# A change to a kernel

A Trainium2 kernel in raw Bass. Each change is traced through the code before it is run; then its result is given, and at the end why.

## The inputs

From the reference program:

~~~python
kernel_name = 'mk_macaron_d2_jaxref_r8_10a10f'
~~~

The reference program's inputs, by name, type and shape:

~~~text
L0_attn_x: float32 [8, 256, 128]
L0_attn_gamma: float32 [128]
L0_attn_beta: float32 [128]
L0_attn_W_in: float32 [128, 256]
L0_attn_conv_w: float32 [3, 1, 128]
L0_attn_conv_b: float32 [128]
L0_attn_W_xp: float32 [128, 64]
L0_attn_W_Bg: float32 [128, 16]
L0_attn_W_Cg: float32 [128, 16]
L0_attn_W_dt: float32 [64, 128]
L0_attn_b_dt: float32 [128]
L0_attn_W_Bp: float32 [16, 128]
L0_attn_W_Cp: float32 [16, 128]
L0_attn_A: float32 [128]
L0_attn_D_skip: float32 [128]
L0_attn_W_out: float32 [128, 128]
L0_ffn_Wr1: float32 [128, 32]
L0_ffn_br1: float32 [32]
L0_ffn_Wr2: float32 [32, 8]
L0_ffn_br2: float32 [8]
L0_ffn_Ws1: float32 [128, 512]
L0_ffn_bs1: float32 [512]
L0_ffn_Ws2: float32 [512, 128]
L0_ffn_bs2: float32 [128]
L0_ffn_We1: float32 [8, 128, 512]
L0_ffn_be1: float32 [8, 512]
L0_ffn_We2: float32 [8, 512, 128]
L0_ffn_be2: float32 [8, 128]
L1_attn_splat_positions: float32 [64, 128]
L1_attn_splat_log_scales: float32 [64]
L1_attn_splat_amplitudes: float32 [64]
L1_attn_Wv: float32 [128, 128]
L1_attn_Wo: float32 [128, 128]
L1_ffn_W_r: float32 [128, 128]
L1_ffn_W_k: float32 [128, 128]
L1_ffn_W_v: float32 [128, 128]
L1_ffn_mu_r: float32 [128]
L1_ffn_mu_k: float32 [128]
~~~

## The kernel

This version passes the check below. Parts that the changes do not touch are left out, as marked.

~~~python
import math
from contextlib import ExitStack
import concourse.bass as bass
from concourse import mybir
ALU = mybir.AluOpType
ACT = mybir.ActivationFunctionType
AX = mybir.AxisListType
F32 = mybir.dt.float32
F32R = mybir.dt.float32r
U32 = mybir.dt.uint32
P = 128
CHUNK = 512
TILES = CHUNK // P
SEQ = 256
SEQS = CHUNK // SEQ
EPS = 1e-5
EPS_ATTN = 1e-8
LOOKAHEAD = 3
# ... lines 19 to 29 left out
SA_A = ["T", "xb", "z", "dt", "B", "C", "out"]
SA_R = ["T", "k", "r", "v"]
SA_L = ["T", "xp", "Et", "MT", "B", "sum", "out"]
STEP = {
# ... lines 34 to 110 left out
    "pe r_key1": 31,
    "pe r_receptance1": 32,
    "pe r_value1": 34,
    "pool f_rstd": 8,
    "pool gate_exponent": 21,
# ... lines 116 to 121 stand in the diff
    "dve gate_logits": 20,
    "dve gate_top": 22,
    "dve gate_weights": 26,
    "dve gate_split": 34,
    "pe f_turn": 11,
    "pe f_router": 15,
    "pe f_logits": 19,
    "pe f_turn_w": 32,
    "pe bc": 1,
# ... lines 131 to 133 left out
def macaron_kernel(nc, d, out):
    x_in = d["L0_attn_x"]
    C = x_in.shape[2]
    N_TOK = x_in.shape[0] * x_in.shape[1]
    N_CHUNK = N_TOK // CHUNK
    E, _, I = d["L0_ffn_We1"].shape
    RH = d["L0_ffn_Wr1"].shape[1]
    Q = E + 1
    IT = I // P
    STEPS = Q * IT
    N_SLOT = 2 * N_CHUNK
    RK, DS = d["L0_attn_W_dt"].shape[0], d["L0_attn_W_Bp"].shape[0]
    S = d["L1_attn_splat_positions"].shape[0]
    assert C == P and x_in.shape[1] == SEQ and E == 8 and STEPS % Z_BANKS == 0 and STEPS % H_BUFS == 0
    with ExitStack() as ctx:
        def sb(name, shape, dt=F32):
            return ctx.enter_context(nc.sbuf_tensor(name, shape, dt))
        def sem(name):
            return ctx.enter_context(nc.semaphore(name))
        def bank(name):
            return ctx.enter_context(nc.psum_tensor(name, [P, CHUNK], F32))
        x = sb("x_res", [P, N_TOK])
        w1_raw = sb("w1_raw", [P, Q, I])
        w2_raw = sb("w2_raw", [P, Q, IT, C])
        w1_hi, w1_lo = sb("w1_hi", [P, Q, I], F32R), sb("w1_lo", [P, Q, I], F32R)
        w2_hi, w2_lo = sb("w2_hi", [P, Q, IT, C], F32R), sb("w2_lo", [P, Q, IT, C], F32R)
        ident = sb("ident", [P, P])
        f_stat, f_mv, f_rstd = sb("f_stat", [P, TILES, 6]), sb("f_mv", [P, TILES, 2]), sb("f_rstd", [P, TILES])
        f_xh = sb("f_xh", [P, CHUNK])
        xT_hi, xT_lo = sb("xT_hi", [P, 2, CHUNK], F32R), sb("xT_lo", [P, 2, CHUNK], F32R)
        h = [sb(f"h{i}", [P, CHUNK]) for i in range(H_BUFS)]
        h_hi = [sb(f"h_hi{i}", [P, CHUNK], F32R) for i in range(H_BUFS)]
        h_lo = [sb(f"h_lo{i}", [P, CHUNK], F32R) for i in range(H_BUFS)]
        acc = sb("acc", [P, CHUNK])
        weighted = [sb(f"weighted{i}", [P, CHUNK]) for i in range(2)]
        w_bc = [sb(f"w_bc{i}", [P, CHUNK]) for i in range(2)]
        wr1_raw = sb("wr1_raw", [P, P])
        wr1_hi, wr1_lo = sb("wr1_hi", [P, P], F32R), sb("wr1_lo", [P, P], F32R)
        wr2 = sb("wr2", [RH + 1, E])
        br1 = sb("br1", [RH, 1])
        r1 = sb("r1", [RH + 1, CHUNK])
        base_e, base_root_e = sb("base_e", [P, TILES, E]), sb("base_root_e", [P, TILES])
        lg_max, ex = sb("lg_max", [P, TILES]), sb("ex", [P, TILES, E])
        lg = sb("lg", [P, TILES, E])
        ex_sum, ex_rec = sb("ex_sum", [P, TILES]), sb("ex_rec", [P, TILES])
        gates, top = sb("gates", [P, TILES, E]), sb("top", [P, TILES, 8])
# ... lines 180 to 182 left out
        expert_no_i, expert_no = sb("expert_no_i", [P, E], mybir.dt.int32), sb("expert_no", [P, E])
        pick = [sb(f"pick{i}", [P, TILES, E]) for i in range(2)]
        pickw = [sb(f"pickw{i}", [P, TILES, E]) for i in range(2)]
        w_tok = sb("w_tok", [P, TILES, E])
        wT = sb("wT", [40, CHUNK], F32R)
        sel = sb("sel", [40, E, P], F32R)
        sel_raw = sb("sel_raw", [40, E, P])
        zero_row = sb("zero_row", [40, CHUNK])
        ROWS = IT * Q + Q + 11
        rows = sb("rows", [ROWS, P])
        cols = sb("cols", [P, ROWS])
        w_in = sb("w_in", [P, 2 * C])
        w_xp, w_bg, w_cg = sb("w_xp", [P, RK]), sb("w_bg", [P, DS]), sb("w_cg", [P, DS])
        w_dt, w_bp, w_cp = sb("w_dt", [RK, C]), sb("w_bp", [DS, C]), sb("w_cp", [DS, C])
        w_out = sb("w_out", [P, C])
# ... lines 198 to 205 left out
        pos_sq = sb("pos_sq", [S, P])
        nhalf_p2, logs, amp = sb("nhalf_p2", [S, 1]), sb("logs", [S, 1]), sb("amp", [S, 1])
        amp2, inv_s2 = sb("amp2", [S, 1]), sb("inv_s2", [S, 1])
# ... lines 209 to 213 left out
        assert I == CHUNK
        side = [w1_raw[:, q, :] for q in range(Q)] + [sb(f"side{i}", [P, CHUNK])[:, :] for i in range(3)]
# ... lines 216 to 226 left out
        row_loads = []
        r0 = 0
        for name, view, n in [
            ("bs1", d["L0_ffn_bs1"].rearrange("(a b) -> a b", b=P), IT),
            ("be1", d["L0_ffn_be1"].rearrange("e (a b) -> (e a) b", b=P), E * IT),
            ("bs2", d["L0_ffn_bs2"].rearrange("(a b) -> a b", b=P), 1),
            ("be2", d["L0_ffn_be2"], E),
# ... lines 234 to 242 left out
        ]:
            at[name] = r0
            row_loads.append((r0, n, view))
            r0 += n
        assert r0 == ROWS
        def col(name, i=0):
# ... lines 249 to 259 stand in the diff
        f_bn, f_stats, f_rstd_in, f_rstd_done, f_xh_done = (sem(n) for n in (
            "f_bn", "f_stats", "f_rstd_in", "f_rstd_done", "f_xh_done"))
        s_bn, s_stats, s_rstd_steps, s_rstd_done, s_xh_done = (sem(n) for n in (
            "s_bn", "s_stats", "s_rstd_steps", "s_rstd_done", "s_xh_done"))
        sf_written, sf_read = sem("sf_written"), sem("sf_read")
        sa_written, sa_read = sem("sa_written"), sem("sa_read")
        xT_hi_made, wT_hi_made = sem("xT_hi_made"), sem("wT_hi_made")
        gate_step, gate_exp, gate_ratio, gate_diff, gate_w = (sem(n) for n in (
            "gate_step", "gate_exp", "gate_ratio", "gate_diff", "gate_w"))
        z_ready, h_ready, hi_ready, lo_ready, y_step = (sem(n) for n in (
            "z_ready", "h_ready", "hi_ready", "lo_ready", "y_step"))
        y_read, acc_added, accT_ready = sem("y_read"), sem("acc_added"), sem("accT_ready")
        a_abs = sem("a_abs")
        a_res, a_mid, a_conv, a_act, a_soft, a_relu, a_delta, a_decay, a_drive, a_scan, a_y, a_gated = (sem(n) for n in (
            "a_res", "a_mid", "a_conv", "a_act", "a_soft", "a_relu", "a_delta", "a_decay", "a_drive",
            "a_scan", "a_y", "a_gated"))
        r_prev, r_mixed, r_sq, r_prod, r_done = (sem(n) for n in ("r_prev", "r_mixed", "r_sq", "r_prod", "r_done"))
        l_sq_done, l_exp, l_gs, l_rec = (sem(n) for n in ("l_sq_done", "l_exp", "l_gs", "l_rec"))
        stored = sem("stored")
        wait_carried = sem("wait_carried")
        def wait(eng, s, value):
            if not isinstance(value, int) or value > 0:
                eng.wait_ge(s, value)
        def wait_apart(eng, s, value):
            wait(eng, s, value)
            if not isinstance(value, int):
                eng.sem_inc(wait_carried, 1)
        def sf_at(s, use):
            if isinstance(s, int) and s == -1:
                return SF_PREP.index(use)
            order = SF_LAST if isinstance(s, int) and s == N_SLOT - 1 else SF_FULL
            return len(SF_FULL) * s + len(SF_PREP) + order.index(use)
        SA_A0 = len(SA_SETUP)
        SA_T0 = SA_A0 + N_CHUNK * len(SA_A)
# ... lines 294 to 302 left out
        def xs(c, t=None):
            if t is None:
                return x[:, bass.ds(c * CHUNK, CHUNK)]
            return x[:, bass.ds(c * CHUNK + t * P, P)]
        def tile(a, t):
            return a[:, t * P:(t + 1) * P]
        def prepared(s):
            return sf_at(s - 1, "T") + 1
        block = ctx.enter_context(nc.Block())
        def at_step(plan, k, *args):
# ... lines 313 to 345 stand in the diff
            (w_cp[:, :], d["L0_attn_W_Cp"]), (w_out[:, :], d["L0_attn_W_out"]),
            (ffn_raw[:, 0, :], d["L1_ffn_W_k"]), (ffn_raw[:, 1, :], d["L1_ffn_W_r"]),
            (ffn_raw[:, 2, :], d["L1_ffn_W_v"]), (ffn_raw[:, 3, :], d["L1_attn_Wv"]), (wo[:, :], d["L1_attn_Wo"]),
            (pos[:, :], d["L1_attn_splat_positions"]),
# ... lines 350 to 355 stand in the diff
            def const(ins):
                nonlocal made
                made += 1
                ins.then_inc(consts_made, 1)
                pool.wait_ge(consts_made, made)
            const(pool.memset(ident[:, :], 0.0))
            const(pool.affine_select(out=ident[:, :], in_=ident[:, :], compare_op=ALU.not_equal, fill=1.0, base=0,
                                     pattern=[[-1, P]], channel_multiplier=1))
            def late_consts():
                const(pool.memset(sel_raw[:, :, :], 0.0))
                for off in (0, 32):
                    const(pool.affine_select(out=sel_raw[:, :, :], in_=sel_raw[:, :, :], compare_op=ALU.not_equal,
                                             fill=1.0, base=-off, pattern=[[-1, E], [0, P]], channel_multiplier=1))
                const(pool.iota(expert_no_i[:, :], pattern=[[1, E]], base=0, channel_multiplier=0))
            def f_rstd_of(n):
                wait_apart(pool, f_stats, n + 1)
                pool.tensor_scalar(f_rstd[:, :], f_mv[:, :, 1], EPS, None, ALU.add).then_inc(f_rstd_in, 1)
# ... lines 373 to 378 left out
                wait(pool, gate_diff, n + 1)
                pool.tensor_tensor(ratio[:, :], base_root_e[:, :], diff[:, :], ALU.pow).then_inc(gate_ratio, 1)
            def add(s, q):
                wait(pool, y_read, s * (Q + 1) + q + 1)
# ... lines 383 to 389 stand in the diff
                n = j * 6
                wait_apart(pool, s_stats, j + 1)
                pool.tensor_scalar(s_r1[:, :], s_mv[:, :, 1], EPS, None, ALU.add).then_inc(s_rstd_steps, 1)
                wait(pool, s_rstd_steps, n + 1)
# ... lines 394 to 399 left out
                pool.tensor_scalar(s_v2[:, :], s_v2[:, :], EPS, None, ALU.add).then_inc(s_rstd_steps, 1)
# ... lines 401 to 404 left out
            def a_residual(j):
                wait(pool, s_xh_done, j + 1)
                pool.tensor_tensor(xs(j), xs(j), a_xh1[:, :], ALU.add).then_inc(a_res, 1)
            def a_conv_mid(j):
                wait_apart(pool, sa_read, sa_a(j, "xb") + 1)
                pool.tensor_scalar(a_c[:, :].rearrange("p (b s) -> p b s", b=SEQS), xb_pad[:, :, 1:SEQ + 1],
                                   col("conv_w", 1), col("conv_b"), ALU.mult, ALU.add).then_inc(a_mid, 1)
# ... lines 412 to 426 left out
            def t_rstd(j, o):
                n = 6 * N_CHUNK + (j * 3 + o) * 1
                wait_apart(pool, s_stats, N_CHUNK + j * 3 + o + 1)
                pool.tensor_scalar(s_r1[:, :], s_mv[:, :, 1], EPS, None, ALU.add).then_inc(s_rstd_steps, 1)
                wait(pool, s_rstd_steps, n + 1)
                pool.tensor_tensor(s_r1[:, :], s_r1[:, :], mhalf_exp[:, :], ALU.pow).then_inc(s_rstd_done, 1)
            def r_shift(o2):
                def work(j):
                    wait_apart(pool, sa_read, sa_r(j, o2, "T") + 1)
                    prev = xT_pad[:, :, 0:SEQ]
                    for n, dst in ((0, r_tk), (1, r_tr)):
                        pool.tensor_scalar(dst[:, :].rearrange("p (b s) -> p b s", b=SEQS), prev,
# ... lines 439 to 463 left out
            def slot(s, prep, side):
                for k in range(STEPS):
                    if k == 1 and not (isinstance(s, int) and s == 0):
                        add(s - 1, E)
                    if k % IT == 1 and 2 <= k // IT:
                        add(s, k // IT - 1)
                    if prep:
                        at_step(PREP_POOL, k, s + 1)
                    if isinstance(s, int) and s == 0 and k % IT == 2 and k // IT + 2 < Q:
                        split_hi(k // IT + 2)
                    if side == "A":
                        at_step(A_POOL, k, s - 1)
                    if side == "T":
                        at_step(T_POOL, k, s - (N_CHUNK + 1))
            pool.wait_ge(dve_zeros, 1)
            f_rstd_of(0)
# ... lines 480 to 486 stand in the diff
            slot(0, True, None)
            with pool.Fori(1, N_CHUNK + 1) as s:
                slot(s, True, "A")
            with pool.Fori(N_CHUNK + 1, N_SLOT - 1) as s:
                slot(s, True, "T")
            slot(N_SLOT - 1, False, "T")
            add(N_SLOT - 1, E)
            for _, work in T_POOL:
# ... lines 495 to 507 stand in the diff
                wait(act, lo_ready, n + 1 - H_BUFS)
                if not hi_on_vector(k):
                    wait(act, y_step, n + 1 - H_BUFS)
                    act.activation(h_hi[k % H_BUFS][:, :], z[k % Z_BANKS][:, :], ACT.Silu,
# ... lines 512 to 514 left out
            def spread(s, q):
                wait(act, sf_written, sf_at(s, f"b{q}") + 1)
                wait(act, y_read, s * (Q + 1) + (q if q >= 2 else q - 2))
                act.activation(w_bc[q % 2][:, :], SF[:, :], ACT.Copy).then_inc(sf_read, 1)
# ... lines 519 to 527 left out
            def a_softplus(j):
                act.preload_act_table_set("natural_log_exp_and_others")
                wait(act, a_abs, j + 1)
                act.activation(a_l[:, :], a_l[:, :], ACT.Exp).then_inc(a_soft, 1)
# ... lines 532 to 534 left out
                act.activation(a_dA[:, :], a_dl[:, :], ACT.Exp, scale=col("A")).then_inc(a_decay, 1)
# ... lines 536 to 540 left out
            def r_evac(o2):
                def work(j):
                    wait(act, sa_written, sa_r(j, o2, "T") + 1)
                    act.activation(xT_pad[:, :, 1:SEQ + 1], SA[:, :].rearrange("p (b s) -> p b s", b=SEQS),
                                   ACT.Copy).then_inc(sa_read, 1)
# ... lines 546 to 551 left out
            def r_sigmoid(o2):
                def work(j):
                    wait(act, sa_written, sa_r(j, o2, "r") + 1)
                    act.activation(r_rr[:, :], SA[:, :], ACT.Tanh, scale=0.5).then_inc(sa_read, 1)
                return work
            def l_evac(j):
                wait(act, sa_written, sa_l(j, "T") + 1)
                act.activation(l_xT[:, :], SA[:, :], ACT.Copy).then_inc(sa_read, 1)
            def l_gauss(j):
                wait(act, sa_read, sa_l(j, "xp") + 1)
                for b in range(SEQS):
                    act.activation(l_E[0:S, b * SEQ:(b + 1) * SEQ], l_dd[0:S, b * SEQ:(b + 1) * SEQ], ACT.Exp,
                                   scale=inv_s2[:, :], accum_out=gsum[:, b:b + 1]).then_inc(l_exp, 1)
            def l_evac_E(j):
                wait(act, sa_written, sa_l(j, "Et") + 1)
                act.activation(l_Et[:, 0:TILES * S], SA[:, 0:TILES * S], ACT.Copy).then_inc(sa_read, 1)
# ... lines 568 to 575 left out
                ("act r_relu1", r_relu(1)),
                ("act r_sigmoid1", r_sigmoid(1)),
            ]
            def slot(s, prep, side):
                for k in range(STEPS):
# ... lines 581 to 598 stand in the diff
                slot(s, True, "A")
            with act.Fori(N_CHUNK + 1, N_SLOT - 1) as s:
                slot(s, True, "T")
            slot(N_SLOT - 1, False, "T")
            for _, work in T_ACT:
                work(N_CHUNK - 1)
        @block.vector
        def _(dve):
# ... lines 607 to 614 left out
            def norm_apply(c, dst, mv, rstd):
                for t in range(TILES):
                    last = dve.tensor_scalar(tile(dst, t), xs(c, t), mv[:, t, 0:1], rstd[:, t:t + 1],
                                             ALU.subtract, ALU.mult)
                return last
            def chunk_of(n):
                return n % N_CHUNK if isinstance(n, int) else n & (N_CHUNK - 1)
# ... lines 622 to 626 left out
            def f_split(n):
                wait(dve, sf_written, sf_at(n - 1, "T") + 1)
                par = n % 2 if isinstance(n, int) else n & 1
# ... lines 630 to 634 left out
            def gate_logits(n):
                wait(dve, sf_written, sf_at(n - 1, "L") + 1)
                logits = SF[:, 0:TILES * E].rearrange("p (t e) -> p t e", e=E)
                dve.tensor_reduce(lg_max[:, :], logits, AX.X, ALU.max).then_inc(gate_step, 1)
                wait(dve, gate_step, GATE * n + 1)
                dve.tensor_tensor(lg[:, :, :], logits, lg_max[:, :].unsqueeze(2).to_broadcast([P, TILES, E]),
                                  ALU.subtract).then_inc(sf_read, 1)
            def gate_top(n):
                g = GATE * n
                wait(dve, gate_exp, n + 1)
                dve.tensor_reduce(ex_sum[:, :], ex[:, :, :], AX.X, ALU.add).then_inc(gate_step, 1)
                wait(dve, gate_step, g + 2)
                dve.reciprocal(ex_rec[:, :], ex_sum[:, :]).then_inc(gate_step, 1)
                wait(dve, gate_step, g + 3)
                dve.tensor_tensor(gates[:, :, :], ex[:, :, :], ex_rec[:, :].unsqueeze(2).to_broadcast([P, TILES, E]),
                                  ALU.mult).then_inc(gate_step, 1)
                wait_apart(dve, gate_step, g + 4)
                for t in range(TILES):
                    last = dve.max(top[:, t, :], gates[:, t, :])
                last.then_inc(gate_step, 1)
                wait(dve, gate_step, g + 5)
                dve.tensor_tensor(diff[:, :], top[:, :, 1], top[:, :, 0], ALU.subtract).then_inc(gate_diff, 1)
                for t in range(TILES):
                    last = dve.max_index(top_at[:, t, :], top[:, t, :], gates[:, t, :])
                last.then_inc(gate_step, 1)
                wait(dve, gate_step, g + 6)
                dve.tensor_copy(top_atf[:, :, :], top_at[:, :, 0:2]).then_inc(gate_step, 1)
                wait(dve, gate_step, g + 7)
                for i in range(2):
                    dve.tensor_tensor(pick[i][:, :, :], expert_no[:, :].unsqueeze(1).to_broadcast([P, TILES, E]),
                                      top_atf[:, :, i:i + 1].to_broadcast([P, TILES, E]), ALU.is_equal)\
                        .then_inc(gate_step, 1)
            def gate_weights(n):
                g = GATE * n + 9
                wait(dve, gate_ratio, n + 1)
                dve.tensor_scalar(ratio1[:, :], ratio[:, :], 1.0, None, ALU.add).then_inc(gate_step, 1)
                wait(dve, gate_step, g + 1)
                dve.reciprocal(tw[:, :, 0], ratio1[:, :]).then_inc(gate_step, 1)
                wait(dve, gate_step, g + 2)
                dve.tensor_tensor(tw[:, :, 1], tw[:, :, 0], ratio[:, :], ALU.mult).then_inc(gate_step, 1)
                wait(dve, gate_step, g + 3)
                for i in range(2):
                    dve.tensor_tensor(pickw[i][:, :, :], pick[i][:, :, :], tw[:, :, i:i + 1].to_broadcast([P, TILES, E]),
                                      ALU.mult).then_inc(gate_step, 1)
                wait(dve, gate_step, g + 5)
                dve.tensor_tensor(w_tok[:, :, :], pickw[0][:, :, :], pickw[1][:, :, :], ALU.add).then_inc(gate_w, 1)
                dve.tensor_scalar(lg_max[:, :], lg_max[:, :], 0.0, None, ALU.mult).then_inc(gate_step, 2)
            def gate_split(n):
                wait(dve, sf_written, sf_at(n - 1, "W") + 1)
                dve.tensor_copy(wT[0:E, :], SF[0:E, :]).then_inc(wT_hi_made, 1)
                wait(dve, wT_hi_made, n + 1)
                dve.tensor_tensor(wT[32:32 + E, :], SF[0:E, :], wT[0:E, :].bitcast(F32), ALU.subtract)\
                    .then_inc(sf_read, 1)
# ... lines 688 to 696 left out
            def combine(s, q):
                wait(dve, y_step, s * STEPS + IT * (q + 1))
                if q == 0:
                    dve.tensor_scalar(acc[:, :], y[0][:, :], col("bs2"), None, ALU.add).then_inc(y_read, 1)
                    return
                wait(dve, sf_read, sf_at(s, f"b{q - 1}") + 1)
                wait(dve, acc_added, s * E + q - 2)
                dve.scalar_tensor_tensor(weighted[q % 2][:, :], y[q % Y_BANKS][:, :], col_of("bs2", q),
                                         w_bc[(q - 1) % 2][:, :], ALU.add, ALU.mult).then_inc(y_read, 1)
            def finish(s):
                wait(dve, accT_ready, s + 1)
# ... lines 708 to 717 stand in the diff
                dve.wait_ge(sa_written, sa_setup("small") + 1)
                dve.tensor_copy(small[:, 0:S], SA[:, 0:S])
                dve.tensor_copy(w_xpT, SA[0:RK, S:S + P])
                dve.tensor_copy(w_bgT, SA[0:DS, S + P:S + 2 * P])
                dve.tensor_copy(w_cgT, SA[0:DS, S + 2 * P:S + 3 * P]).then_inc(sa_read, 1)
# ... lines 723 to 726 left out
                dve.wait_ge(sa_written, sa_setup("products") + 1)
                dve.tensor_copy(prod[:, :, :], SA[:, :].rearrange("p (a b) -> p a b", a=4)).then_inc(sa_read, 1)
            def setup_scalars():
                dve.wait_ge(side_loaded, 16 * len(SIDE_LOADS))
                dve.tensor_scalar(one_mu[:, 0:1], col("mu_k"), -1.0, 1.0, ALU.mult, ALU.add)
# ... lines 732 to 740 stand in the diff
                ("dve setup_ffn1", setup_ffn1),
                ("dve setup_scalars", setup_scalars),
                ("dve setup_products", setup_products),
            ]
            def a_moments(j):
                wait_apart(dve, y_read, (Q + 1) * (j + 1))
                dve.wait_ge(w_split, 2 * Q)
# ... lines 748 to 752 left out
            def a_affine(j):
                wait(dve, sa_written, sa_a(j, "T") + 1)
                dve.tensor_scalar(a_xnT[:, :], SA[:, :], col("gamma"), col("beta"), ALU.mult, ALU.add)\
# ... lines 756 to 760 left out
            def a_conv_sides(j):
                c = a_c[:, :].rearrange("p (b s) -> p b s", b=SEQS)
                wait(dve, a_mid, j + 1)
                dve.scalar_tensor_tensor(c, xb_pad[:, :, 0:SEQ], col("conv_w", 0), c, ALU.mult, ALU.add)\
                    .then_inc(a_conv, 1)
                wait(dve, a_conv, 2 * j + 1)
                dve.scalar_tensor_tensor(c, xb_pad[:, :, 2:SEQ + 2], col("conv_w", 2), c, ALU.mult, ALU.add)\
                    .then_inc(a_conv, 1)
            def a_dt(j):
                wait(dve, sa_written, sa_a(j, "dt") + 1)
                dve.tensor_scalar(a_u[:, :], SA[:, :], col("b_dt"), None, ALU.add).then_inc(sa_read, 1)
# ... lines 772 to 774 left out
            def a_delta_sum(j):
                wait(dve, a_soft, 2 * j + 2)
                wait(dve, a_relu, j + 1)
                dve.tensor_tensor(a_dl[:, :], a_dl[:, :], a_l[:, :], ALU.add).then_inc(a_delta, 1)
# ... lines 779 to 782 left out
            def a_recurrence(j):
                wait(dve, a_drive, j + 1)
                wait(dve, a_decay, j + 1)
                for b in range(SEQS):
                    last = dve.tensor_tensor_scan(a_h[:, b * SEQ:(b + 1) * SEQ], a_dA[:, b * SEQ:(b + 1) * SEQ],
                                                  a_dB[:, b * SEQ:(b + 1) * SEQ], 0.0, ALU.mult, ALU.add)
                last.then_inc(a_scan, 1)
            def a_times_C(j):
                wait(dve, sa_written, sa_a(j, "C") + 1)
                wait(dve, a_scan, j + 1)
                dve.tensor_tensor(a_h[:, :], SA[:, :], a_h[:, :], ALU.mult).then_inc(sa_read, 1)
                wait(dve, sa_read, sa_a(j, "C") + 1)
                dve.scalar_tensor_tensor(a_h[:, :], a_xact[:, :], col("D"), a_h[:, :], ALU.mult, ALU.add)\
                    .then_inc(a_y, 1)
            def a_add(j):
                wait(dve, sa_written, sa_a(j, "out") + 1)
                wait(dve, a_res, j + 1)
                dve.tensor_tensor(xs(j), SA[:, :], xs(j), ALU.add).then_inc(sa_read, 1)
# ... lines 801 to 813 left out
            def t_moments(j, o, before):
                before(j)
                norm_stats(j, s_stat, s_mv, s_bn, s_stats, N_CHUNK + j * 3 + o)
            def t_norm(j, o, dst):
                wait(dve, s_rstd_done, N_CHUNK + j * 3 + o + 1)
                norm_apply(j, dst, s_mv, s_r1).then_inc(s_xh_done, 1)
            def r_first(j):
                wait_apart(dve, y_read, (Q + 1) * (j + N_CHUNK + 1))
                wait(dve, sa_read, SA_T0)
            def r_mix(o2):
                def work(j):
                    now = xT_pad[:, :, 1:SEQ + 1]
                    for n, (t, dst, mu) in enumerate(((r_tk, r_xk, "mu_k"), (r_tr, r_xr, "mu_r"))):
                        wait(dve, r_prev, 4 * j + 2 * o2 + n + 1)
                        dve.scalar_tensor_tensor(dst[:, :].rearrange("p (b s) -> p b s", b=SEQS), now, col(mu),
                                                 t[:, :].rearrange("p (b s) -> p b s", b=SEQS), ALU.mult, ALU.add)\
                            .then_inc(r_mixed, 1)
                return work
            def r_out(o2):
                def work(j):
                    wait(dve, sa_written, sa_r(j, o2, "v") + 1)
                    wait(dve, sa_read, sa_r(j, o2, "r") + 1)
                    dve.scalar_tensor_tensor(r_t[:, :], r_rr[:, :], 1.0, SA[:, :], ALU.add, ALU.mult)\
                        .then_inc(sa_read, 1)
                    wait(dve, sa_read, sa_r(j, o2, "v") + 1)
                    dve.scalar_tensor_tensor(xs(j), r_t[:, :], 0.25, xs(j), ALU.mult, ALU.add).then_inc(r_done, 1)
                return work
            def l_distance(j):
                wait(dve, sa_written, sa_l(j, "xp") + 1)
                dve.tensor_scalar(l_dd[0:S, :], SA[0:S, :], nhalf_p2[:, :], 0.0, ALU.add, ALU.min)\
# ... lines 844 to 853 left out
            def l_sums(j):
                wait(dve, sa_written, sa_l(j, "sum") + 1)
                dve.tensor_scalar(den[:, :], SA[:, 0:TILES], EPS_ATTN, None, ALU.add).then_inc(sa_read, 1)
                wait(dve, sa_read, sa_l(j, "sum") + 1)
                dve.reciprocal(rden[:, :], den[:, :]).then_inc(l_rec, 1)
            def l_out(j):
                wait(dve, sa_written, sa_l(j, "out") + 1)
                wait(dve, l_rec, j + 1)
                for t in range(TILES):
                    last = dve.scalar_tensor_tensor(xs(j, t), tile(SA, t), rden[:, t:t + 1], xs(j, t),
                                                    ALU.mult, ALU.add)
                last.then_inc(sa_read, 1)
            T_DVE = [
# ... lines 867 to 870 left out
                ("dve t_moments1", lambda j: t_moments(j, 1, lambda j: wait_apart(dve, r_done, 2 * j + 1))),
# ... lines 872 to 877 left out
                ("dve t_moments2", lambda j: t_moments(j, 2, lambda j: wait_apart(dve, sa_read, sa_l(j, "out") + 1))),
                ("dve t_norm2", lambda j: t_norm(j, 2, r_xh)),
                ("dve r_mix1", r_mix(1)),
                ("dve r_out1", r_out(1)),
# ... lines 882 to 889 stand in the diff
                    dve.wait_ge(sa_read, SA_T0)
                f_moments(n)
            PREP_DVE = [
                ("dve f_moments", f_moments_next),
                ("dve f_norm", lambda n, side: f_norm(n)),
                ("dve f_split", lambda n, side: f_split(n)),
                ("dve gate_logits", lambda n, side: gate_logits(n)),
                ("dve gate_top", lambda n, side: gate_top(n)),
                ("dve gate_weights", lambda n, side: gate_weights(n)),
                ("dve gate_split", lambda n, side: gate_split(n)),
            ]
            def slot(s, prep, side):
                first = isinstance(s, int) and s == 0
                for k in range(STEPS):
                    lo(s, k)
                    if k == 1 and not first:
                        combine(s - 1, E)
                    if k == STEP["dve finish"] and not first:
# ... lines 908 to 915 stand in the diff
                        at_step(SETUP_DVE, k)
                    if side == "A":
                        at_step(A_DVE, k, s - 1)
                    if side == "T":
                        at_step(T_DVE, k, s - (N_CHUNK + 1))
            for ap, value in ((mhalf_exp[:, :], -0.5), (base_e[:, :, :], math.e), (base_root_e[:, :], math.exp(0.5)),
# ... lines 922 to 928 stand in the diff
            dve.wait_ge(sa_written, sa_setup("cols") + 1)
            dve.tensor_copy(cols[:, :], SA[:, 0:ROWS]).then_inc(sa_read, 1)
            dve.wait_ge(router_hi, 1)
            dve.tensor_tensor(wr1_lo[:, :], wr1_raw[:, :], wr1_hi[:, :].bitcast(F32), ALU.subtract)\
                .then_inc(router_split, 1)
            dve.memset(xb_pad[:, :, :], 0.0)
# ... lines 935 to 952 stand in the diff
            with dve.Fori(N_CHUNK + 1, N_SLOT - 1) as s:
                slot(s, True, "T")
            slot(N_SLOT - 1, False, "T")
            combine(N_SLOT - 1, E)
            finish(N_SLOT - 1)
            for _, work in T_DVE:
                work(N_CHUNK - 1)
        @block.tensor
        def _(pe):
            def parity(s):
                return s % 2 if isinstance(s, int) else s & 1
            def three(dst, w_hi, w_lo, m_hi, m_lo, start, stop):
                pe.matmul(dst, w_hi, m_hi, start=start, stop=False)
                pe.matmul(dst, w_hi, m_lo, start=False, stop=False)
                return pe.matmul(dst, w_lo, m_hi, start=False, stop=stop)
            def z_tile(s, k):
                q, i = divmod(k, IT)
                if k == 0:
                    wait(pe, sf_read, prepared(s))
                if isinstance(s, int) and s == 0 and i == 0:
                    pe.wait_ge(w_split, 2 * q + 1)
                wait(pe, h_ready, s * STEPS + k + 1 - Z_BANKS)
                par = parity(s)
                three(z[k % Z_BANKS][:, :], w1_hi[:, q, i * P:(i + 1) * P], w1_lo[:, q, i * P:(i + 1) * P],
                      xT_hi[:, par, :], xT_lo[:, par, :], True, True).then_inc(z_ready, 1)
            def y_tile(s, k):
                q, i = divmod(k, IT)
                if isinstance(s, int) and s == 0 and i == 0:
                    pe.wait_ge(w_split, 2 * q + 2)
                if i == 0:
                    wait(pe, y_read, s * (Q + 1) + q + 1 - Y_BANKS)
                wait(pe, lo_ready, s * STEPS + k + 1)
                three(y[q % Y_BANKS][:, :], w2_hi[:, q, i, :], w2_lo[:, q, i, :],
                      h_hi[k % H_BUFS][:, :], h_lo[k % H_BUFS][:, :], i == 0, i == IT - 1).then_inc(y_step, 1)
            def turn_acc(s):
                wait(pe, acc_added, E * (s + 1))
                wait(pe, y_read, s * (Q + 1) + Q - 1)
                for t in range(TILES):
                    last = pe.transpose(tile(y[1], t), tile(acc, t), ident[:, :])
# ... lines 992 to 994 left out
            def bc(s, q):
                use_sf(s, f"b{q}")
                pe.matmul(SF[:, :], sel[:, q, :], wT[:, :], start=True, stop=True).then_inc(sf_written, 1)
            def f_turn(n):
                use_sf(n - 1, "T")
                wait(pe, f_xh_done, n + 1)
                for t in range(TILES):
                    last = pe.transpose(tile(SF, t), tile(f_xh, t), ident[:, :])
# ... lines 1003 to 1008 left out
            def f_logits(n):
                use_sf(n - 1, "L")
                for t in range(TILES):
                    last = pe.matmul(SF[:, t * E:(t + 1) * E], tile(r1, t), wr2[:, :], start=True, stop=True)
                last.then_inc(sf_written, 1)
            def f_turn_w(n):
                use_sf(n - 1, "W")
                wait(pe, gate_w, n + 1)
                for t in range(TILES):
                    last = pe.transpose(SF[0:E, t * P:(t + 1) * P], w_tok[:, t, :], ident[:, :])
                last.then_inc(sf_written, 1)
            def turn_cols():
                pe.wait_ge(rows_loaded, 16 * len(row_loads))
                pe.transpose(SA[:, 0:ROWS], rows[:, :], ident[0:ROWS, 0:ROWS]).then_inc(sa_written, 1)
            def turn_small():
                pe.wait_ge(side_loaded, 16 * len(SIDE_LOADS))
                pe.wait_ge(sa_read, sa_setup("small"))
                pe.transpose(SA[:, 0:S], pos[:, :], ident[0:S, 0:S])
                pe.transpose(SA[0:RK, S:S + P], w_xp[:, :], ident[:, :])
                pe.transpose(SA[0:DS, S + P:S + 2 * P], w_bg[:, :], ident[:, :])
                pe.transpose(SA[0:DS, S + 2 * P:S + 3 * P], w_cg[:, :], ident[:, :]).then_inc(sa_written, 1)
            def turn_ffn1():
                pe.wait_ge(sa_read, sa_setup("ffn1"))
                for n in range(4):
                    last = pe.transpose(tile(SA, n), ffn_raw[:, n, :], ident[:, :])
# ... lines 1034 to 1045 left out
            def a_turn(j):
                wait(pe, sa_read, sa_a(j, "T"))
                wait(pe, s_xh_done, j + 1)
                for t in range(TILES):
                    last = pe.transpose(tile(SA, t), tile(a_xh2, t), ident[:, :])
                last.then_inc(sa_written, 1)
            def a_project(use, w, src):
                def work(j):
# ... lines 1054 to 1056 left out
                    pe.matmul(SA[:, :], w, src[:, :], start=True, stop=True).then_inc(sa_written, 1)
# ... lines 1058 to 1064 left out
            A_PE = [
                ("pe a_turn", a_turn),
                ("pe a_xb", a_project("xb", w_in[:, 0:C], a_xnT)),
                ("pe a_z", a_project("z", w_in[:, C:2 * C], a_xnT)),
                ("pe a_dt", a_project("dt", prod[:, 0, :], a_xact)),
                ("pe a_B", a_project("B", prod[:, 1, :], a_xact)),
                ("pe a_C", a_project("C", prod[:, 2, :], a_xact)),
                ("pe a_output", a_output),
            ]
            def t_turn(src, at_use, o):
                def work(j):
                    wait(pe, sa_read, at_use(j))
                    wait(pe, s_xh_done, N_CHUNK + j * 3 + o + 1)
                    for t in range(TILES):
                        last = pe.transpose(tile(SA, t), tile(src, t), ident[:, :])
# ... lines 1080 to 1108 left out
            def l_turn_E(j):
                wait(pe, sa_read, sa_l(j, "Et"))
                wait_apart(pe, l_exp, 2 * j + 2)
                for t in range(TILES):
                    last = pe.transpose(SA[:, t * S:(t + 1) * S], l_E[0:S, t * P:(t + 1) * P], ident[0:S, 0:S])
# ... lines 1114 to 1159 left out
            PREP_PE = [
# ... lines 1161 to 1163 left out
                ("pe f_turn_w", f_turn_w),
            ]
            def slot(s, prep, side, more):
                first = isinstance(s, int) and s == 0
                for k in range(STEPS):
                    if k + LOOKAHEAD < STEPS:
                        z_tile(s, k + LOOKAHEAD)
                    elif more:
# ... lines 1172 to 1178 stand in the diff
                    if first:
                        at_step(SETUP_PE, k)
                    if side == "A":
                        at_step(A_PE, k, s - 1)
                    if side == "T":
                        at_step(T_PE, k, s - (N_CHUNK + 1))
                    y_tile(s, k)
# ... lines 1186 to 1198 stand in the diff
            with pe.Fori(N_CHUNK + 1, N_SLOT - 1) as s:
                slot(s, True, "T", True)
            slot(N_SLOT - 1, False, "T", False)
            turn_acc(N_SLOT - 1)
            for _, work in T_PE:
                work(N_CHUNK - 1)
_INS = [
# ... lines 1206 to 1208 left out
    "L0_ffn_br2", "L0_ffn_Ws1", "L0_ffn_bs1", "L0_ffn_Ws2", "L0_ffn_bs2", "L0_ffn_We1", "L0_ffn_be1",
    "L0_ffn_We2", "L0_ffn_be2", "L1_attn_splat_positions", "L1_attn_splat_log_scales",
# ... lines 1211 to 1230 left out
~~~

## The check

Each version is built for the chip and then run in the instruction-level simulator with its race detector on. The run must end, and the outputs must be finite and agree with the reference within bounds. A version can fail by a data race, a semaphore race, a deadlock, NaN or inf, wrong values, a read of memory that it has not written, or a refusal by the build. The simulator fills memory that was never written with NaN and refuses most reads of bytes that still belong to an earlier tile. The race detector takes semaphore waits and drains, with what follows from them, as order. Queue order serves between TensorE's matmuls and transposes, except in the row-tile case below; on another engine it does not order a compute instruction's write after an earlier compute instruction's read, whatever the distance. It also counts as data races, when nothing orders them, two engines on one PSUM bank and 32-partition quadrant, reads included; two matmuls from different row tiles of one tiling mode into one bank and quadrant; and two Pool instructions in which different Q7 cores both read or both write the same 16 partitions, the cores being counted from each operand's start partition. A wait on an engine's compute instruction covers its earlier compute instructions. Most reads of SBUF or PSUM bytes last written under another tensor's name are refused, padding included.

## Change 1, to the kernel above

~~~diff
--- before.py
+++ after.py
@@ -116,6 +116,12 @@
     "pool gate_ratio": 24,
     "act router_relu": 16,
     "act spread": 3,
+    "act spread0": 6,
+    "act setup_scales": 33,
+    "pe f_turn_w0": 4,
+    "dve gate_top0": 1,
+    "dve gate_weights0": 2,
+    "dve gate_split0": 5,
     "dve f_moments": 7,
     "dve f_norm": 9,
     "dve f_split": 13,
@@ -249,11 +255,13 @@
             return cols[:, at[name] + i:at[name] + i + 1]
         def col_of(name, k):
             return cols[:, at[name] + k:at[name] + k + 1]
-        x_loaded = [sem(f"x_loaded{c}") for c in range(N_CHUNK)]
-        w_loaded = [sem(f"w_loaded{q}") for q in range(Q)]
+        x_loaded, x_rest_loaded = sem("x_loaded"), sem("x_rest_loaded")
+        LOTS = [0, 1, 2, 3, 4, 6, Q]
+        w_loaded = {q: sem(f"w_loaded{q}") for q in LOTS[:-1]}
         rows_loaded, router_loaded, side_loaded = sem("rows_loaded"), sem("router_loaded"), sem("side_loaded")
         consts_made = sem("consts_made")
         dve_consts, dve_zeros = sem("dve_consts"), sem("dve_zeros")
+        w0_hi_made = sem("w0_hi_made")
         w_hi_made, w_split = sem("w_hi_made"), sem("w_split")
         router_hi, router_split = sem("router_hi"), sem("router_split")
         setup_act = sem("setup_act")
@@ -313,33 +321,6 @@
             for name, work in plan:
                 if STEP[name] == k:
                     work(*args)
-        @block.sync
-        def _(sp):
-            tok = x_in.rearrange("b s c -> (b s) c").rearrange("(c t p) f -> c p t f", p=P, t=TILES)
-            def load_x(c):
-                sp.dma_start(x[:, c * CHUNK:(c + 1) * CHUNK].rearrange("p (t f) -> p t f", f=C), tok[c])\
-                    .then_inc(x_loaded[c], 16)
-            def load_expert(q):
-                w1 = d["L0_ffn_Ws1"] if q == 0 else d["L0_ffn_We1"][q - 1]
-                w2 = d["L0_ffn_Ws2"] if q == 0 else d["L0_ffn_We2"][q - 1]
-                sp.dma_start(w1_raw[:, q, :], w1).then_inc(w_loaded[q], 16)
-                sp.dma_start(w2_raw[:, q, :, :], w2.rearrange("(i p) c -> p i c", p=P)).then_inc(w_loaded[q], 16)
-            load_x(0)
-            load_expert(0)
-            load_expert(1)
-            load_x(1)
-            load_expert(2)
-            load_expert(3)
-            load_x(2)
-            load_x(3)
-            for q in range(4, Q):
-                load_expert(q)
-            res = out.rearrange("b s c -> (b s) c").rearrange("(c t p) f -> c p t f", p=P, t=TILES)
-            for c in range(N_CHUNK):
-                sp.wait_ge(r_done, 2 * c + 2)
-                sp.dma_start(res[c], x[:, c * CHUNK:(c + 1) * CHUNK].rearrange("p (t f) -> p t f", f=C))\
-                    .then_inc(stored, 16)
-            sp.wait_ge(stored, 16 * N_CHUNK)
         SIDE_LOADS = [
             (w_in[:, :], d["L0_attn_W_in"]), (w_xp[:, :], d["L0_attn_W_xp"]), (w_bg[:, :], d["L0_attn_W_Bg"]),
             (w_cg[:, :], d["L0_attn_W_Cg"]), (w_dt[:, :], d["L0_attn_W_dt"]), (w_bp[:, :], d["L0_attn_W_Bp"]),
@@ -350,6 +331,36 @@
             (logs[:, :], d["L1_attn_splat_log_scales"].rearrange("(a b) -> a b", b=1)),
             (amp[:, :], d["L1_attn_splat_amplitudes"].rearrange("(a b) -> a b", b=1)),
         ]
+        @block.sync
+        def _(sp):
+            tok = x_in.rearrange("b s c -> (b s) c").rearrange("(t p) f -> p t f", p=P)
+            def load_x(t0, t1, s):
+                sp.dma_start(x[:, t0 * C:t1 * C].rearrange("p (t f) -> p t f", f=C), tok[:, t0:t1]).then_inc(s, 16)
+            def load_experts(q0, q1):
+                if q0 == 0:
+                    sp.dma_start(w1_raw[:, 0, :], d["L0_ffn_Ws1"]).then_inc(w_loaded[0], 16)
+                    sp.dma_start(w2_raw[:, 0, :, :], d["L0_ffn_Ws2"].rearrange("(i p) c -> p i c", p=P))\
+                        .then_inc(w_loaded[0], 16)
+                    return
+                sp.dma_start(w1_raw[:, q0:q1, :], d["L0_ffn_We1"][q0 - 1:q1 - 1].rearrange("e p i -> p e i"))\
+                    .then_inc(w_loaded[q0], 16)
+                w2 = d["L0_ffn_We2"][q0 - 1:q1 - 1].rearrange("e (i p) c -> p (e i) c", p=P)
+                sp.dma_start(w2_raw[:, q0:q1, :, :].rearrange("p e i c -> p (e i) c"), w2)\
+                    .then_inc(w_loaded[q0], 16)
+            load_x(0, TILES, x_loaded)
+            load_experts(0, 1)
+            load_experts(1, 2)
+            load_x(TILES, N_TOK // P, x_rest_loaded)
+            for q0, q1 in zip(LOTS[2:-1], LOTS[3:]):
+                load_experts(q0, q1)
+            for dst, src in SIDE_LOADS:
+                sp.dma_start(dst, src).then_inc(side_loaded, 16)
+            res = out.rearrange("b s c -> (b s) c").rearrange("(c t p) f -> c p t f", p=P, t=TILES)
+            for c in range(N_CHUNK):
+                sp.wait_ge(r_done, 2 * c + 2)
+                sp.dma_start(res[c], x[:, c * CHUNK:(c + 1) * CHUNK].rearrange("p (t f) -> p t f", f=C))\
+                    .then_inc(stored, 16)
+            sp.wait_ge(stored, 16 * N_CHUNK)
         @block.gpsimd
         def _(pool):
             made = 0
@@ -383,7 +394,8 @@
                 wait(pool, acc_added, s * E + q - 1)
                 pool.tensor_tensor(acc[:, :], acc[:, :], weighted[q % 2][:, :], ALU.add).then_inc(acc_added, 1)
             def split_hi(q):
-                pool.wait_ge(w_loaded[q], 32)
+                if q in LOTS:
+                    pool.wait_ge(w_loaded[q], 32)
                 pool.tensor_copy(w1_hi[:, q, :], w1_raw[:, q, :]).then_inc(w_hi_made, 1)
                 pool.tensor_copy(w2_hi[:, q, :, :], w2_raw[:, q, :, :]).then_inc(w_hi_made, 1)
             def a_rstd(j):
@@ -480,7 +492,6 @@
             pool.wait_ge(router_loaded, 16 * 4)
             pool.tensor_copy(wr1_hi[:, :], wr1_raw[:, :]).then_inc(router_hi, 1)
             late_consts()
-            split_hi(0)
             gate_exponent(0)
             gate_ratio_of(0)
             split_hi(1)
@@ -495,13 +506,16 @@
                 work(N_CHUNK - 1)
         @block.scalar
         def _(act):
+            def load_rows(loads):
+                for r, n, view in loads:
+                    act.dma_start(rows[r:r + n, :], view).then_inc(rows_loaded, 16)
+            load_rows(row_loads[0:2])
             for dst, src in ((wr1_raw[:, 0:RH], d["L0_ffn_Wr1"]),
                              (br1[:, :], d["L0_ffn_br1"].rearrange("(a b) -> a b", b=1)),
                              (wr2[0:RH, :], d["L0_ffn_Wr2"]),
                              (wr2[RH:RH + 1, :], d["L0_ffn_br2"].rearrange("(a b) -> a b", a=1))):
                 act.dma_start(dst, src).then_inc(router_loaded, 16)
-            for r, n, view in row_loads:
-                act.dma_start(rows[r:r + n, :], view).then_inc(rows_loaded, 16)
+            load_rows(row_loads[2:])
             def silu(s, k):
                 n = s * STEPS + k
                 wait(act, z_ready, n + 1)
@@ -581,18 +595,23 @@
                     silu(s, k)
                     if prep:
                         at_step([("act router_relu", router_relu)], k, s + 1)
-                    if k % IT == STEP["act spread"] % IT and 0 <= k // IT - STEP["act spread"] // IT < E:
-                        spread(s, k // IT - STEP["act spread"] // IT)
+                    if isinstance(s, int) and s == 0 and k == STEP["act setup_scales"]:
+                        act.wait_ge(side_loaded, 16 * len(SIDE_LOADS))
+                        act.activation(inv_s2[:, :], logs[:, :], ACT.Exp, scale=-2.0).then_inc(setup_act, 1)
+                    if isinstance(s, int) and s == 0 and k == STEP["act spread0"]:
+                        spread(s, 0)
+                    q = (k - STEP["act spread"]) // IT
+                    if (k - STEP["act spread"]) % IT == 0 and 0 <= q < E and not (isinstance(s, int) and s + q == 0):
+                        spread(s, q)
                     if side == "A":
                         at_step(A_ACT, k, s - 1)
                     if side == "T":
                         at_step(T_ACT, k, s - (N_CHUNK + 1))
+            act.wait_ge(w_loaded[0], 32)
+            act.activation(w1_hi[:, 0, :], w1_raw[:, 0, :], ACT.Copy).then_inc(w0_hi_made, 1)
+            act.activation(w2_hi[:, 0, :, :], w2_raw[:, 0, :, :], ACT.Copy).then_inc(w0_hi_made, 1)
             act.wait_ge(router_loaded, 16 * 4)
             router_relu(0)
-            for dst, src in SIDE_LOADS:
-                act.dma_start(dst, src).then_inc(side_loaded, 16)
-            act.wait_ge(side_loaded, 16 * len(SIDE_LOADS))
-            act.activation(inv_s2[:, :], logs[:, :], ACT.Exp, scale=-2.0).then_inc(setup_act, 1)
             act.wait_ge(sa_read, sa_setup("cols") + 1)
             slot(0, True, None)
             with act.Fori(1, N_CHUNK + 1) as s:
@@ -708,10 +727,11 @@
                 dve.scalar_tensor_tensor(xs(chunk_of(s)), y[1][:, :], 0.5, xs(chunk_of(s)), ALU.mult, ALU.add)\
                     .then_inc(y_read, 1)
             def split_lo(q):
-                wait(dve, w_hi_made, 2 * q + 1)
+                hi_made, n = (w0_hi_made, 0) if q == 0 else (w_hi_made, 2 * (q - 1))
+                wait(dve, hi_made, n + 1)
                 dve.tensor_tensor(w1_lo[:, q, :], w1_raw[:, q, :], w1_hi[:, q, :].bitcast(F32), ALU.subtract)\
                     .then_inc(w_split, 1)
-                wait(dve, w_hi_made, 2 * q + 2)
+                wait(dve, hi_made, n + 2)
                 dve.tensor_tensor(w2_lo[:, q, :, :], w2_raw[:, q, :, :], w2_hi[:, q, :, :].bitcast(F32), ALU.subtract)\
                     .then_inc(w_split, 1)
             def setup_small():
@@ -732,9 +752,9 @@
                 dve.tensor_scalar(one_mu[:, 1:2], col("mu_r"), -1.0, 1.0, ALU.mult, ALU.add)
                 dve.tensor_tensor(amp2[:, :], amp[:, :], amp[:, :], ALU.mult)
                 dve.tensor_tensor(pos_sq[:, :], pos[:, :], pos[:, :], ALU.mult).then_inc(dve_consts, 1)
+                dve.wait_ge(dve_consts, 2)
+                dve.tensor_reduce(nhalf_p2[:, :], pos_sq[:, :], AX.X, ALU.add).then_inc(dve_consts, 1)
                 dve.wait_ge(dve_consts, 3)
-                dve.tensor_reduce(nhalf_p2[:, :], pos_sq[:, :], AX.X, ALU.add).then_inc(dve_consts, 1)
-                dve.wait_ge(dve_consts, 4)
                 dve.tensor_scalar(nhalf_p2[:, :], nhalf_p2[:, :], -0.5, None, ALU.mult).then_inc(dve_consts, 1)
             SETUP_DVE = [
                 ("dve setup_small", setup_small),
@@ -882,8 +902,7 @@
             ]
             def f_moments_next(n, side):
                 if side is None:
-                    for c in range(1, N_CHUNK):
-                        dve.wait_ge(x_loaded[c], 16)
+                    dve.wait_ge(x_rest_loaded, 16)
                 elif side == "A":
                     wait_apart(dve, sa_read, sa_a(n - 2, "T"))
                 else:
@@ -908,8 +927,11 @@
                         finish(s - 1)
                     if k % IT == 1 and 1 <= k // IT:
                         combine(s, k // IT - 1)
-                    if first and k % IT == 3 and k // IT + 2 < Q:
-                        split_lo(k // IT + 2)
+                    if first:
+                        at_step([("dve gate_top0", gate_top), ("dve gate_weights0", gate_weights),
+                                 ("dve gate_split0", gate_split)], k, 0)
+                        if k % IT == 0 and k // IT + 1 < Q:
+                            split_lo(k // IT + 1)
                     if prep:
                         at_step(PREP_DVE, k, s + 1, side)
                     if first:
@@ -922,7 +944,7 @@
                               (wr1_raw[:, RH:P], 0.0), (nhalf[:, :], -0.5), (r1[RH:RH + 1, :], 1.0)):
                 last = dve.memset(ap, value)
             last.then_inc(dve_zeros, 1)
-            dve.wait_ge(x_loaded[0], 16)
+            dve.wait_ge(x_loaded, 16)
             f_moments(0)
             f_norm(0)
             f_split(0)
@@ -935,18 +957,13 @@
             dve.memset(xT_pad[:, :, :], 0.0)
             dve.memset(zero_row[:, :], 0.0).then_inc(dve_zeros, 1)
             split_lo(0)
+            gate_logits(0)
             dve.wait_ge(dve_zeros, 2)
             dve.wait_ge(consts_made, 6)
             dve.tensor_copy(expert_no[:, :], expert_no_i[:, :])
             dve.tensor_copy(sel[:, :, :], sel_raw[:, :, :])
             dve.tensor_copy(wT[:, :], zero_row[:, :]).then_inc(dve_consts, 1)
             dve.wait_ge(dve_consts, 1)
-            gate_logits(0)
-            gate_top(0)
-            gate_weights(0)
-            gate_split(0)
-            split_lo(1)
-            dve.tensor_copy(lg_max[:, 0:1], ident[:, 0:1]).then_inc(dve_consts, 1)
             slot(0, True, None)
             with dve.Fori(1, N_CHUNK + 1) as s:
                 slot(s, True, "A")
@@ -1172,7 +1189,11 @@
                         z_tile(s + 1, k + LOOKAHEAD - STEPS)
                     if k == STEP["pe turn_acc"] and not first:
                         turn_acc(s - 1)
-                    if k % IT == STEP["pe bc"] and k // IT < E:
+                    if first and k == STEP["pe f_turn_w0"]:
+                        pe.wait_ge(dve_consts, 1)
+                        f_turn_w(0)
+                        bc(0, 0)
+                    if k % IT == STEP["pe bc"] and k // IT < E and not (first and k // IT == 0):
                         bc(s, k // IT)
                     if prep:
                         at_step(PREP_PE, k, s + 1)
@@ -1186,13 +1207,12 @@
             pe.wait_ge(consts_made, 2)
             f_turn(0)
             turn_cols()
+            z_tile(0, 0)
             pe.wait_ge(router_split, 1)
             f_router(0)
-            for k in range(LOOKAHEAD):
+            for k in range(1, LOOKAHEAD):
                 z_tile(0, k)
             f_logits(0)
-            pe.wait_ge(dve_consts, 1)
-            f_turn_w(0)
             slot(0, True, None, True)
             with pe.Fori(1, N_CHUNK + 1) as s:
                 slot(s, True, "A", True)
~~~

### Trace

1. The hunks, in order.
- `STEP`: six new names, among them `"dve gate_top0": 1`, `"dve gate_weights0": 2`, `"dve gate_split0": 5`, `"pe f_turn_w0": 4`, `"act spread0": 6`, `"act setup_scales": 33`.
- Semaphores: `x_loaded` and `x_rest_loaded` replace a list; `w_loaded` becomes a dict keyed by `LOTS`; `w0_hi_made` is new.
- Sync: loads are merged into lots, and the `SIDE_LOADS` DMAs move here.
- Pool: `split_hi` waits only for `q in LOTS`; `split_hi(0)` leaves the preamble.
- ACT: row loads are reordered, `w1_hi`/`w2_hi` for expert 0 are made here, `inv_s2` moves to k=33, `spread(0, 0)` moves to k=6.
- DVE: `split_lo` takes its count from two semaphores, `dve_consts` values shift by one, `gate_top(0)`, `gate_weights(0)`, `gate_split(0)` and `split_lo(1)` move into slot 0, and the `lg_max` copy goes.
- PE: `z_tile(0, 0)` goes ahead of `f_router(0)`; `f_turn_w(0)` and `bc(0, 0)` move to k=4 of slot 0.

2. Sizes. `assert I == CHUNK` gives I=512, so IT=4. E=8, Q=9, STEPS=36. `LOTS` is [0, 1, 2, 3, 4, 6, 9].

3. Loads. `zip(LOTS[2:-1], LOTS[3:])` yields (2,3), (3,4), (4,6), (6,9). With (0,1) and (1,2) every expert 0..8 is loaded once. Each lot posts two increments of 16 on its own semaphore, so 32 means both have landed, which agrees with the Trainium skill's DMA page: only the full count says the data is there. `split_hi(5)`, `split_hi(7)` and `split_hi(8)` carry no wait, but Pool has already waited for lots 4 and 6 in `split_hi(4)` and `split_hi(6)`. The view `"e (i p) c -> p (e i) c"` merges e (stride 512·C) with i (stride 128·C, count 4), a uniform step of 128·C, so it is a legal view. Dim 0 of the SBUF side stays the partitions.

4. Is x complete for readers? `x_loaded` covers tiles 0..3, and `f_moments(0)` waits 16 on it. The rest is covered by `x_rest_loaded` 16 in `f_moments_next` with `side is None`. The token map `(t p)` places global tile t at columns t·C, the same position as chunk c, tile t−4c. Closed.

5. `dve_consts`. The zero-row group posts 1, `pos_sq` posts 2, and the reduce waits for 2 and posts 3; the last operation waits for 3. The removed `lg_max` copy accounts for the shift. Consistent.

6. Does the preamble reach slot 0? PE `z_tile(0, 0)` waits `w_split` 1, from DVE `split_lo(0)`. That waits `w0_hi_made` 1 and 2, from two ACT activations that wait only `w_loaded[0]` 32. ACT does these before `router_relu(0)`, so nothing returns to PE. DVE posts `router_split` and copies `cols` before `split_lo(0)`; `turn_cols` precedes `z_tile(0, 0)` on PE. Then `f_router(0)`, `router_relu(0)`, `f_logits(0)` and `gate_logits(0)` follow in turn. `consts_made` 6 is 2 early constants plus 1+2+1 in `late_consts`, all ahead of `gate_exponent(0)` on Pool. No cycle appears in the printed part, and DVE arrives at `slot(0, True, None)`.

7. DVE slot 0, k=0. `lo(s, k)` comes first; it serves step 0, which ACT and PE can supply. Then, as `first` holds, `at_step([("dve gate_top0", gate_top), ...], k, 0)` runs only works whose `STEP[name] == k`. The three values are 1, 2 and 5, so nothing is issued at k=0. Next, `if k % IT == 0 and k // IT + 1 < Q:` has 0 % 4 == 0 and 1 < 9, so `split_lo(1)` is issued at k=0.

8. What does `split_lo(1)` wait for? `hi_made, n = (w0_hi_made, 0) if q == 0 else (w_hi_made, 2 * (q - 1))` gives `w_hi_made` and n=0, hence `wait(dve, hi_made, n + 1)` is a wait for `w_hi_made` ≥ 1. The printed increments of `w_hi_made` are the two copies in `split_hi`. With `split_hi(0)` gone, the first is `split_hi(1)`.

9. Can Pool reach `split_hi(1)` first? The printed queue order is `late_consts()`, `gate_exponent(0)`, `gate_ratio_of(0)`, `split_hi(1)`, `slot(0, True, None)`. The ratio work has `wait(pool, gate_diff, n + 1)` ahead of the `ALU.pow`, so with n=0 it waits for `gate_diff` ≥ 1. `wait` drops only values of 0 or less, so this one is emitted. Pool takes its instructions in queue order, and nothing lets `split_hi(1)` pass the blocked wait.

10. Who raises `gate_diff`? Only `dve.tensor_tensor(diff[:, :], ...).then_inc(gate_diff, 1)` inside `gate_top`. Its first call is `gate_top(0)`, which now sits at DVE k=1, and PREP's copy for n=1 is at k=22. Both lie behind `split_lo(1)` on the DVE queue. The earlier `gate_logits(0)` posts `gate_step` and `sf_read`, which can release `gate_exponent(0)`, but not `gate_diff`.

11. The chain therefore closes: DVE at k=0 holds on `w_hi_made` 1; that needs Pool's `split_hi(1)`; Pool holds on `gate_diff` 1; that needs DVE's `gate_top(0)` at k=1. Both waits stand at 0, and no other engine raises either semaphore in the printed code. The old text avoided it, as `gate_top(0)` preceded `split_lo(1)`.

12. Remaining places. Later trips of the same pairing are sound: for q=4, `split_lo(4)` is at DVE k=12 while Pool's `split_hi(4)` is at k=10, after `f_rstd` at 8, which needs DVE step 7. For q=8, DVE k=28 follows Pool k=26, after `gate_ratio` at 24, which needs DVE step 22. So only q=1 is caught. On PE, `z_tile(0, 4)` is issued at k=1 and waits `w_split` 3, which `split_lo(1)` would post, so PE stalls as well. For ACT, `spread0` at 6 follows `bc(0, 0)` at 4.

13. Weighing. The cycle in step 11 does not depend on timing: it is fixed by two queue orders and two waits. No earlier race, unwritten read or refused operand was found in the preamble. The forecast is a run that stops early in slot 0 with DVE and Pool waiting on each other.

Verdict before the run: it deadlocks (chance of passing: 3 in 100).

### Result

The version deadlocked.

~~~text
DeadlockException: Deadlock detected!
simulate(): machine quiescent with 29 timeline(s) still parked — deadlock:
  core 0 I-121: parked on SemWait { wait: SyncWait { sync_type: semaphore, id: 139, ant_name: Some("gate_diff"), wait_mode: sem_ge_imm, wait_value: Some(1), wait_reg: None }, receive_overhead_ns: 35 }
  core 0 I-1678: parked on SemWait { wait: SyncWait { sync_type: semaphore, id: 115, ant_name: Some("w_hi_made"), wait_mode: sem_ge_imm, wait_value: Some(1), wait_reg: None }, receive_overhead_ns: 7 }
[cut]
~~~

## Trying a fix

Step 11 found this: I-121 is Pool parked on `gate_diff` 1, I-1678 is DVE parked on `w_hi_made` 1; the message is cut there. Pool must issue `split_hi(1)` before `gate_ratio_of(0)`; this keeps the change's DVE placement. Later pairs, step 12, need no mending.

~~~diff
--- before.py
+++ after.py
@@ -494,6 +494,6 @@
             late_consts()
             gate_exponent(0)
+            split_hi(1)
             gate_ratio_of(0)
-            split_hi(1)
             slot(0, True, None)
             with pool.Fori(1, N_CHUNK + 1) as s:
~~~

`split_hi(1)` now waits only for `w_loaded[1]` behind `gate_exponent(0)`, which `gate_logits(0)` releases in the preamble. DVE then passes `split_lo(1)` and reaches `gate_top(0)`, which releases the ratio. PE at k=4 waits for `gate_split(0)` at DVE k=5, whose z tiles are already issued. The risk is a second fault hidden until now, such as a left-out wait on the old `dve_consts` total or a buffer count too small for that hold. Chance of passing: 80 in 100.

The patched version passed the check.

The pass confirms that the cycle is gone and that no hidden second fault shows in the check; the patched version was not run on a chip. The patch cures the fault by a swap on Pool's queue and keeps the whole change. `gate_ratio_of(0)` now sits behind the wait for `w_loaded[1]`. That `gate_logits(0)` releases `gate_exponent(0)` rests on left-out lines. No other place needs mending.

## Why change 1 failed

The rule comes from the code: each engine takes its queue in order, so two waits whose producers each sit behind the other wait can never end. Before the change, DVE ran `gate_top(0)` ahead of `split_lo(1)`, which protected the same Pool order. The Trainium skill's hang guide lists an unsatisfiable set of semaphore waits as a cause of kernel hangs, so a chip would hang too (not run).

The trace in hindsight. The forecast was right. Steps 7 to 11 decided it, and the message confirms both waits, each for value 1. Recounted and found to hold: IT=4 and Q=9; `split_lo(4)` at 12 against `split_hi(4)` at 10; `split_lo(8)` at 28 against `split_hi(8)` at 26; `consts_made` 2+1+2+1=6; `z_tile(0, 4)` at k=1 waiting `w_split` 3.

Step 7's claim that `lo` can be served at step 0, and step 9's taking the `gate_diff` wait for the body of `gate_ratio_of`, lean on left-out lines. The message settles both as far as the cycle goes. The pass of the patched version bears out step 12's finding that only q=1 is caught.

To carry over. When a change alters the order of waits and producers on an engine's queue, take each wait that now stands ahead of work it used to follow. Find the instruction that brings its semaphore to the awaited count, and check that nothing ahead of that producer on its queue waits, directly or through other engines, for work now behind the wait.
